# Conditioned graph attention layers followed by a relational graph convolution

A Trainium2 kernel in raw Bass, and a series of changes to it. Each change is traced through the code, then its result is given.

The kernel turns the edge list into per-tile counts with one-hot matmuls and stores the log counts over `SCALE`, or -1e30 where there is no edge, as the attention bias `Lb`. For each of `NB` layers and `NH` heads the tensor engine projects, scores and transposes, the scalar engine applies bias and `Exp`, and the vector engine computes row maxima, reciprocals and the product into `OT`. Layer norms conditioned by `condS` and an MLP follow each attention block. A last phase walks windows of edges, gathers rows of `x1_dram` by indirect DMA and sums them through per-edge coefficients. Each engine runs its own block, and counted semaphores order the engines; `Chain` also makes an engine wait for its own previous instruction.

## The inputs

The reference program's inputs, by name, type and shape:

~~~text
x: float32 [1250, 512]
src: int32 [21250]
dst: int32 [21250]
edge_type_32: int32 [21250]
edge_weight1: float32 [21250, 1]
node_vec1: float32 [1250, 1]
L0_gnn_f_w1: float32 [64, 16]
L0_gnn_f_b1: float32 [16]
L0_gnn_f_w2: float32 [16, 16]
L0_gnn_f_b2: float32 [16]
L0_gnn_s1_w: float32 [4, 16, 512]
L0_gnn_s1_b: float32 [4, 512]
L0_gnn_b1_w: float32 [4, 16, 512]
L0_gnn_b1_b: float32 [4, 512]
L0_gnn_wq: float32 [4, 512, 512]
L0_gnn_bq: float32 [4, 512]
L0_gnn_wk: float32 [4, 512, 512]
L0_gnn_bk: float32 [4, 512]
L0_gnn_wv: float32 [4, 512, 512]
L0_gnn_bv: float32 [4, 512]
L0_gnn_wo: float32 [4, 512, 512]
L0_gnn_bo: float32 [4, 512]
L0_gnn_s2_w: float32 [4, 16, 512]
L0_gnn_s2_b: float32 [4, 512]
L0_gnn_b2_w: float32 [4, 16, 512]
L0_gnn_b2_b: float32 [4, 512]
L0_gnn_m_w1: float32 [4, 512, 512]
L0_gnn_m_b1: float32 [4, 512]
L0_gnn_m_w2: float32 [4, 512, 512]
L0_gnn_m_b2: float32 [4, 512]
L1_gnn_bases: float32 [8, 512, 512]
L1_gnn_w_comp: float32 [32, 8]
L1_gnn_h_bias: float32 [512]
~~~

## The kernel

This version passes the check below. Parts that the changes do not touch are left out, as marked.

~~~python
from contextlib import ExitStack
import math
import concourse.bass as bass
from concourse import mybir
F32 = mybir.dt.float32
BF16 = mybir.dt.bfloat16
F16 = mybir.dt.float16
I32 = mybir.dt.int32
ALU = mybir.AluOpType
ACT = mybir.ActivationFunctionType
AX = mybir.AxisListType
P = 128
ds = bass.ds
COND_PART = [0, 0, 1, 0, 1, 2]
WEIGHT_PART = [0, 1, 0, 2, 1, 0]
NEG = -1.0e30
PAD_DST = 2047
class Chain:
    def __init__(self, eng, sem, base=0):
        self.eng, self.sem, self.base, self.n = eng, sem, base, 0
    def __call__(self, ins):
        ins.then_inc(self.sem, 1)
        self.n += 1
        self.eng.wait_ge(self.sem, self.base + self.n)
def graph_kernel(nc, A, out):
    N, D = A["x"].shape
    E = A["src"].shape[0]
    NB = A["L0_gnn_wq"].shape[0]
    NH = 4
    DH = D // NH
    KC = D // P
    NF = A["L0_gnn_f_w1"].shape[0] // 2
    CD = A["L0_gnn_f_w1"].shape[1]
    NT = 10
    TR = N // NT
    NP = NT // 2
    NR, BS = A["L1_gnn_w_comp"].shape
    assert TR * NT == N and TR <= P and DH == P
    SCALE = float(DH) ** -0.5
    KS = CD + 1
    KK = KS * len(COND_PART)
    HALF = -(-E // (2 * P))
    CH = 2 * HALF
    NPIECE = 8
    CH = -(-CH // NPIECE) * NPIECE
    HALF = CH // 2
    PCH = CH // NPIECE
    CHP = CH + 4
    CW, CU = NT, 2
    WD = P // BS
    JW = -(-TR // WD)
    RW, RU = NT * JW, 4
    CHUNKS = [(o, min(512, N - o)) for o in range(0, N, 512)]
    x_r = A["x"].rearrange("(t p) d -> p t d", p=TR)
    out_r = out.rearrange("(t p) d -> p t d", p=TR)
    with ExitStack() as ctx:
        ctx.enter_context(nc.allow_non_contiguous_dma(reason="short columns of biases and tables"))
        def sb(name, shape, dt=F32):
            return ctx.enter_context(nc.sbuf_tensor(name, shape, dt))
        def sem(name):
            return ctx.enter_context(nc.semaphore(name))
        x1_dram = nc.dram_tensor("x1_dram", (N, D), F32).ap()
        chunk_dram = nc.dram_tensor("chunk_dram", (2, CH), F32).ap()
        stack_dram = nc.dram_tensor("stack_dram", (KK, 6 * NB + 2, D), BF16).ap()
        tabc_dram = nc.dram_tensor("tabc_dram", (CW, 4), I32).ap()
        tabr_dram = nc.dram_tensor("tabr_dram", (RW, 4), I32).ap()
        arena = sb("arena", [P, NT * N + KC * N * 2])
        Lb = arena[0:TR, 0:NT * N].rearrange("p (t n) -> p t n", t=NT)
        yT = arena[:, NT * N:NT * N + KC * N].rearrange("p (k n) -> p k n", k=KC)
        OT = arena[:, NT * N + KC * N:NT * N + 2 * KC * N].rearrange("p (k n) -> p k n", k=KC)
        xs_full = sb("xs", [P, NT, D])
        xs = xs_full[0:TR]
        QT = sb("QT", [P, N])
        KT = sb("KT", [P, N])
        V = sb("V", [P, NT, P])
        work = sb("work", [P, 2 * N + 2 * NT * 2 * TR])
        S = work[:, 0:2 * N].rearrange("p (u n) -> p u n", u=2)
        VT = work[:, N:2 * N]
        PT = work[:, 2 * N:].rearrange("p (b k c) -> p b k c", b=2, k=NT)
# ... lines 80 to 91 left out
        coef = sb("coef", [P, CHP, BS])
        rb = sb("rb", [P, 2, 2 * TR])
        small = sb("small", [P, 128])
        tabc = sb("tabc", [1, 4 * CW + 4], I32)
        tabr = sb("tabr", [1, 4 * RW + 4], I32)
        eps = small[:, 0:1]
        iop = small[:, 1:2]
        mx = small[0:TR, 8:18]
        nmx = small[0:TR, 18:28]
        den = small[0:TR, 28:38]
        rden = small[0:TR, 38:48]
        rrec = small[0:TR, 48:58]
        has = small[0:TR, 58:68]
        st6 = small[0:TR, 68:92].rearrange("p (r c) -> p r c", r=4)
        mv = small[0:TR, 92:100].rearrange("p (r c) -> p r c", r=4)
        sd = small[0:TR, 100:104]
        rstd = small[0:TR, 104:108]
        o = 0
        def take(n):
            nonlocal o
            o += n
            assert o <= work.shape[1]
            return work[:, o - n:o]
        ybuf = take(4 * D).rearrange("p (r d) -> p r d", r=4)
        xnb = take(2 * D).rearrange("p (r d) -> p r d", r=2)
        y2T = take(KC * 2 * TR).rearrange("p (k c) -> p k c", k=KC)
        hT = take(KC * 2 * TR).rearrange("p (k c) -> p k c", k=KC)
        ps = ctx.enter_context(nc.psum_tensor("ps", [P, 8 * 512], F32))
        def bank(b, n=1):
            return ps[:, 512 * b:512 * (b + n)]
# ... lines 122 to 163 left out
        WN = 6 * D
# ... lines 165 to 169 left out
        OS = work[:, 0:N].bitcast(BF16).rearrange("p (b n) -> p b n", b=2)
        OD = work[:, N:N + P].bitcast(BF16).rearrange("p (b n) -> p b n", b=2)
        lnt = work[0:TR, N + P:N + P + N].rearrange("p (t n) -> p t n", t=NT)
        bases = arena[:, 0:BS * KC * D].rearrange("p (b k d) -> p b k d", b=BS, k=KC)
        YT = arena[:, BS * KC * D:BS * KC * D + KC * BS * P].rearrange("p (k b n) -> p k b n", k=KC, b=BS)
        G = work[:, 0:2 * RU * D].rearrange("p (s j d) -> p s j d", s=2, j=RU)
        CO = w3f[:, 0:2 * RU * P].rearrange("p (s j c) -> p s j c", s=2, j=RU)
        Y = w3f[:, 1024:2048].rearrange("p (s d) -> p s d", s=2)
        OH = w3f[:, 2048:2048 + RU * WD].rearrange("p (j c) -> p j c", j=RU)
# ... lines 179 to 183 left out
        names = """edge_in edge_rows edge_cols_ps edge_cols chunk_mm chunk_out chunk_in iotas tri_ready
        win_count win_prefix win_tab tab_out tab_in cond_in cond_emb cond_h1 cond_e cond_h cond_c ct_ready
        csp_ready condS_in wf_in wsp_ready wstack_out coef_in etype_in etype_oh coef_ps coef_done
        oh_ready oh_used cnt_done cnt_free cnt_max cnt_ln bias_done x_in memset_done
        w_in proj proj_ev vt_ps v_ready qk scored negmax exped probs_t pt_ready pv r_ps r_ready rden_ready
        ot_ready mlpw_in stats std y_ready cond_ps ln_t lnT_ready wo_ps x_added w1_ps h_ready
        in_even in_odd fin_x fin_std x1_ready x1_out base_in rg_idx rg_in0 rg_in1 rg_coef rg_used y_ps y_sb y_t yT_sb rel_ps rel_read
        rg_std out_ready out_done0 out_done1 dve_pro dve_piece dve_cnt dve_head dve_ln dve_fin dve_rg dve_rgt pool_pro head_loaded gate"""
        s = {n: sem(n) for n in names.split()}
        block = ctx.enter_context(nc.Block())
# ... lines 194 to 209 left out
        STEPS = mlp_steps()
        LNQ = {}
# ... lines 212 to 215 left out
        NLN = len(LNQ)
        assert NLN % 4 == 0
        def ln_base(i):
            return NT + NLN * i
        def last_in_half(k, u0p, nup):
            return u0p + k + nup * ((k + 255) // 256) + 1
        @block.sync
        def _(sp):
            def load(dst, src, s_, n=None):
                sp.dma_start(dst, src).then_inc(s_, 16)
            sp.wait_ge(s["memset_done"], 1)
            for a, name in enumerate(("src", "dst", "edge_type_32")):
                for h in range(2):
                    lo, hi = h * HALF * P, min(E, (h + 1) * HALF * P)
                    rows = (hi - lo) // P
                    load(erow_i[0:rows, a, h, :], A[name][lo:lo + rows * P].rearrange("(c r) -> c r", r=P), s["edge_in"])
# ... lines 232 to 283 left out
            for p in range(NPIECE):
                lo, hi = p * PCH * P, min(E, (p + 1) * PCH * P)
                if p:
                    sp.wait_ge(s["etype_oh"], p)
# ... lines 288 to 328 left out
        def _(pool):
            ch = Chain(pool, s["pool_pro"])
            ch(pool.memset(erow_i[:, 0], 0))
            ch(pool.memset(erow_i[:, 1], PAD_DST))
            ch(pool.memset(erow_i[:, 2], 0))
            ch(pool.memset(erow[:, 3], 0.0))
            pool.sem_inc(s["memset_done"], 1)
            ch(pool.memset(wf, 0.0))
            pool.sem_inc(s["memset_done"], 1)
            ch(pool.memset(ident[:, :], 0.0))
            ch(pool.memset(tri[:, :], 0.0))
            ch(pool.memset(zeros[:, :], 0.0))
            ch(pool.memset(eps, 1e-5))
            ch(pool.memset(ct, 1.0))
            ch(pool.memset(ed[:, 0], 0.0))
            ch(pool.memset(ed[:, 1], float(PAD_DST)))
            ch(pool.memset(ed[:, 2:4], 0.0))
            ch(pool.memset(off1[0:NF], 0.0))
            ch(pool.memset(off2[0:NF], 0.0))
            ch(pool.memset(off1[NF:2 * NF], 0.25))
            ch(pool.memset(off2[NF:2 * NF], math.pi / 2))
            ch(pool.memset(coef[:, CH:CHP, :], 0.0))
            ch(pool.affine_select(out=ident[:, :], in_=ident[:, :], compare_op=ALU.not_equal, fill=1.0, base=0,
                               pattern=[[-1, P]], channel_multiplier=1))
            ch(pool.affine_select(out=tri[:, :], in_=tri[:, :], compare_op=ALU.is_ge, fill=1.0, base=0,
                               pattern=[[-1, P]], channel_multiplier=1))
            ch(pool.iota(iota16[:, :], [[1, N + 32]], base=0, channel_multiplier=0, allow_small_or_imprecise_dtypes=True))
            ch(pool.iota(tI, [[1, CH]], base=0, channel_multiplier=0, allow_small_or_imprecise_dtypes=True))
            ch(pool.iota(tci[:, 11:12], [[1, 1]], base=0, channel_multiplier=1))
            ch(pool.iota(par[:, :], [[-1, P]], base=2 * P, channel_multiplier=1))
            ch(pool.memset(tabr[0:1, 0:4], 0))
            ch(pool.memset(tabc[0:1, 0:4], 0))
            ch(pool.iota(rel, [[1, 1]], base=0, channel_multiplier=1, allow_small_or_imprecise_dtypes=True))
            ch(pool.iota(fri[0:NF], [[1, 1]], base=1, channel_multiplier=1))
            ch(pool.iota(fri[NF:2 * NF], [[1, 1]], base=1, channel_multiplier=1))
            pool.sem_inc(s["iotas"], 1)
            pool.wait_ge(s["x1_out"], 16 * NT)
            pool.wait_ge(s["tab_in"], 32)
            with pool.Fori(0, RW // 2) as wp:
                for sd_ in range(2):
                    w = 2 * wp + sd_
                    first = pool.value_load(tabr[0:1, ds(4 * w + 4, 1)], min_val=0, max_val=CH)
                    u0 = pool.value_load(tabr[0:1, ds(4 * w + 5, 1)], min_val=0, max_val=RW * (CH // RU + 1))
                    nu = pool.value_load(tabr[0:1, ds(4 * w + 6, 1)], min_val=0, max_val=RW * (CH // RU + 1))
                    u0p = pool.value_load(tabr[0:1, ds(4 * w + 1, 1)], min_val=0, max_val=RW * (CH // RU + 1))
                    nup = pool.value_load(tabr[0:1, ds(4 * w + 2, 1)], min_val=0, max_val=CH // RU + 1)
                    with pool.Fori(0, nu) as k_:
                        c = nc.s_assert_within(first + RU * k_, 0, CH)
                        pool.wait_ge(s["rg_used"], last_in_half(k_, u0p, nup))
                        pool.tensor_copy(idx[:, sd_, :], srci[:, ds(c, RU)]).then_inc(s["rg_idx"], 1)
                        pool.wait_ge(s["rg_idx"], u0 + k_ + 1)
                        pool.sem_inc(s["gate"], 1)
                        for j in range(RU):
                            pool.indirect_dma_start(G[:, sd_, j, :], None, x1_dram,
                                                    bass.IndirectOffsetOnAxis(ap=idx[:, sd_, j:j + 1], axis=0)
                                                    ).then_inc(s["rg_in%d" % sd_], 16)
        def act_lnT(act, n, bk, dst):
            act.wait_ge(s["ln_t"], n + 1)
            act.activation(dst, ps_tt[bk][:, 0:KC * P].rearrange("p (k c) -> p k c", k=KC)[:, :, 0:TR],
                           ACT.Copy).then_inc(s["lnT_ready"], 1)
        @block.scalar
        def _(act):
            act.sem_inc(s["proj_ev"], 1)
            act.wait_ge(s["cond_emb"], 1)
            act.activation(emb, ph, ACT.Sin).then_inc(s["cond_emb"], 1)
            act.wait_ge(s["cond_h1"], 1)
            act.activation(ez, ps_s[0:CD, 0:N], ACT.Exp, bias=nb1, scale=-1.0).then_inc(s["cond_e"], 1)
            with act.Fori(0, CW) as w:
                act.wait_ge(s["cnt_max"], w + 1)
                act.activation(lnt, lnt, ACT.Ln).then_inc(s["cnt_ln"], 1)
            for n in range(NT):
                act.wait_ge(s["stats"], n + 1)
                act.activation(sd[:, n % 4:n % 4 + 1], mv[:, n % 4, 1:2], ACT.Sqrt, bias=eps[0:TR]).then_inc(s["std"], 1)
                act_lnT(act, n, n % 2, yT[:, :, n * TR:(n + 1) * TR])
            with act.Fori(0, NB) as i:
                with act.Fori(0, NH) as h:
                    g = i * NH + h
                    for m, (src, dst) in enumerate(((ps_s, QT), (ps_t, KT), (ps_s, VT))):
                        if m == 0:
                            act.wait_ge(s["w_in"], 96 * g + 96)
                        act.wait_ge(s["proj"], 3 * g + m + 1)
                        act.activation(dst[:, 0:N], src[:, 0:N], ACT.Identity, bias=bqkv[:, m:m + 1]
                                       ).then_inc(s["proj_ev"], 1)
                    for a in range(NT + 3):
                        if a < NT:
                            t = a
                            act.wait_ge(s["negmax"], NT * g + t + 1)
                            act.activation(S[0:TR, t % 2], S[0:TR, t % 2], ACT.Exp, bias=nmx[:, t:t + 1], scale=SCALE,
                                           accum_out=den[:, t:t + 1]).then_inc(s["exped"], 1)
                        if 0 <= a - 1 < NT:
                            t = a - 1
                            q, u = divmod(t, 2)
                            act.wait_ge(s["probs_t"], NT * g + t + 1)
# ... lines 422 to 432 left out
                def std(n):
                    act.wait_ge(s["stats"], nb + n + 1)
                    act.activation(sd[:, (n + NT) % 4:(n + NT) % 4 + 1], mv[:, (n + NT) % 4, 1:2], ACT.Sqrt,
                                   bias=eps[0:TR]).then_inc(s["std"], 1)
# ... lines 437 to 470 left out
                        act.wait_ge(s["y_t"], w + 1)
                        act.wait_ge(s["rel_ps"], T + 1)
                        src = bank(2 + sd_).rearrange("p (k n b) -> p k b n", k=KC, b=BS)
                        for k in range(KC):
                            last = act.activation(YT[:, k, :, ds((2 * jp + sd_) * WD, WD)], src[:, k], ACT.Copy)
                        last.then_inc(s["yT_sb"], 1)
                act.wait_ge(s["rg_std"], 2 * T + 1)
                act.activation(sd[:, 0:1], mv[:, 0, 1:2], ACT.Sqrt, bias=eps[0:TR]).then_inc(s["rg_std"], 1)
        @block.tensor
        def _(pe):
            def mm(o_, l_, r_, start=True, stop=True):
                return pe.matmul(o_, l_, r_, start=start, stop=stop)
            pe.sem_inc(s["oh_used"], 2)
            pe.sem_inc(s["rg_used"], 1)
            pe.sem_inc(s["rel_ps"], 1)
            pe.wait_ge(s["iotas"], 1)
            pe.wait_ge(s["edge_rows"], 1)
            for a in range(4):
                for h in range(2):
                    c = (2 * a + h) * P
                    last = pe.transpose(ps[:, c:c + HALF], erow[:, a, h, :], ident[0:HALF, 0:HALF])
            last.then_inc(s["edge_cols_ps"], 1)
            for k, W in enumerate((CW, RW)):
                pe.wait_ge(s["win_count"], k + 1)
                pe.wait_ge(s["tri_ready"], 1)
                mm(bank(7)[0:W, 4 + k:5 + k], tri2[0:W, 0:W], tc_[0:W, 8 + k:9 + k])
                mm(bank(7)[0:W, k:k + 1], tri[0:W, 0:W], tc_[0:W, 8 + k:9 + k]).then_inc(s["win_prefix"], 1)
            pe.wait_ge(s["cond_in"], 80)
            pe.wait_ge(s["cond_emb"], 2)
            pe.wait_ge(s["edge_cols"], 1)
            for c0, cn in CHUNKS:
# ... lines 502 to 533 left out
            def cond_mm(n, t, j):
                for b, dst in enumerate((ps_sc, ps_bi)):
                    last = mm(dst[0:TR, :], condS[0:KK, t * TR:(t + 1) * TR], stack[0:KK, j + b, :])
                last.then_inc(s["cond_ps"], 1)
            def y_transpose(n, slot, bk):
                pe.wait_ge(s["y_ready"], n + 1)
                for k in range(KC):
                    last = pe.transpose(ps_tt[bk][:, k * P:k * P + TR], ybuf[0:TR, slot, k * P:(k + 1) * P],
                                        ident[0:TR, 0:TR])
                last.then_inc(s["ln_t"], 1)
# ... lines 544 to 552 left out
            with pe.Fori(0, NB) as i:
                with pe.Fori(0, NH) as h:
# ... lines 555 to 557 left out
                    for m, dst in enumerate((ps_s, ps_t, ps_s)):
                        if m == 2:
                            pe.wait_ge(s["proj_ev"], 3 * g + 2)
                        for c0, cn in CHUNKS:
                            for k in range(KC):
                                last = mm(dst[:, c0:c0 + cn], wqkv[:, m, k, :], yT[:, k, c0:c0 + cn], k == 0, k == KC - 1)
                        last.then_inc(s["proj"], 1)
                    pe.wait_ge(s["proj_ev"], 3 * g + 4)
                    for t in range(NT):
                        last = pe.transpose(ps_t3[0:TR, t, :], VT[:, t * TR:(t + 1) * TR], ident[:, :])
                    last.then_inc(s["vt_ps"], 1)
                    for a in range(NT + 3):
# ... lines 570 to 588 left out
                        if 0 <= a - 1 < NT:
# ... lines 590 to 599 left out
                            last.then_inc(s["probs_t"], 1)
                            pe.wait_ge(s["rden_ready"], NT * g + t + 1)
                            if u == 0 and q >= 1:
                                pe.wait_ge(s["r_ready"], NP * g + q)
                            mm(ps_r[:, q % 2, u * TR:(u + 1) * TR], rden[:, t:t + 1].broadcast_to([TR, P]),
                               ident[0:TR, 0:TR]).then_inc(s["r_ps"], 1)
                nb = ln_base(i)
                pe.wait_ge(s["mlpw_in"], 80 * i + 96)
                pe.wait_ge(s["ot_ready"], NP * NH * i + NP * NH)
                def out_mm(n, t, lhs, w, j):
                    if n >= 2:
                        pe.wait_ge(s["x_added"], NLN * i + n - 1)
                    dst = ps_a[n % 2][0:TR, :]
                    mm(dst, condS[0:KK, t * TR:(t + 1) * TR], stack[0:KK, j, :], True, False)
                    for k in range(KC):
                        last = mm(dst, lhs(k), w[:, k, :], False, k == KC - 1)
                    last.then_inc(s["wo_ps"], 1)
# ... lines 617 to 644 left out
            with pe.Fori(0, NT) as T:
                with pe.Fori(0, JW // 2) as jp:
                    for sd_ in range(2):
# ... lines 648 to 653 left out
                        with pe.Fori(0, nu) as k_:
                            pe.wait_ge(s["rg_coef"], u0 + k_ + 2)
                            pe.wait_ge(s["rg_in%d" % sd_], 16 * RU * (p0 + k_ + 1))
                            for j in range(RU):
# ... lines 658 to 667 left out
                for b in range(BS):
                    for k in range(KC):
                        last = mm(bank(4)[0:TR, :], YT[:, k, b, 0:TR], bases[:, b, k, :], b + k == 0,
                                  b == BS - 1 and k == KC - 1)
                last.then_inc(s["rel_ps"], 1)
        @block.vector
        def _(dve):
            ch = Chain(dve, s["dve_pro"])
            dve.sem_inc(s["cnt_free"], 1)
            dve.sem_inc(s["y_sb"], 2)
            dve.sem_inc(s["yT_sb"], 2)
            dve.sem_inc(s["rel_read"], 1)
            dve.sem_inc(s["rg_coef"], 1)
            dve.sem_inc(s["out_done0"], 16)
            dve.sem_inc(s["out_done1"], 16)
            nload = sum(1 + ((min(E, (h + 1) * HALF * P) - h * HALF * P) % P != 0) for h in range(2)) * 4
            dve.wait_ge(s["edge_in"], 16 * nload)
            dve.tensor_copy(erow[:, 0:3], erow_i[:, :]).then_inc(s["edge_rows"], 1)
            dve.wait_ge(s["edge_rows"], 1)
            dve.tensor_reduce(cmm[0:HALF, 0, :], erow[:, 1], AX.X, ALU.min)
            dve.tensor_reduce(cmm[0:HALF, 1, :], erow[:, 1], AX.X, ALU.max).then_inc(s["chunk_mm"], 1)
            dve.wait_ge(s["edge_cols_ps"], 1)
            dve.wait_ge(s["iotas"], 1)
            for a in range(4):
                ch(dve.tensor_copy(ed[:, a, 0:CH].rearrange("p (h c) -> p h c", h=2),
                                   ps[:, 2 * a * P:2 * (a + 1) * P].rearrange("p (h c) -> p h c", c=P)[:, :, 0:HALF]))
            ch(dve.tensor_copy(srci[:, :], ed[:, 0, :]))
            dve.sem_inc(s["edge_cols"], 1)
            ch(dve.tensor_scalar(par[:, :], par[:, :], 1, None, ALU.bitwise_and))
            ch(dve.tensor_copy(tri2[:, :], par[:, :]))
            ch(dve.tensor_scalar(tri2[:, :], tri2[:, :], 0.5, None, ALU.is_lt))
            dve.tensor_tensor(tri2[:, :], tri2[:, :], tri[:, :], ALU.mult).then_inc(s["tri_ready"], 1)
            dve.wait_ge(s["chunk_in"], 32)
            for k, (W, width, unit) in enumerate(((CW, TR, CU), (RW, WD, RU))):
# ... lines 702 to 705 left out
                if k == 0:
                    ch(dve.tensor_scalar(lo, tc_[0:W, 4:5], float(TR), None, ALU.mult))
                else:
                    sh = JW.bit_length() - 1
                    assert 1 << sh == JW
                    ch(dve.tensor_scalar(tci[0:W, 8:9], wi, sh, None, ALU.logical_shift_right))
                    ch(dve.tensor_copy(tc_[0:W, 5:6], tci[0:W, 8:9]))
                    ch(dve.tensor_scalar(tc_[0:W, 5:6], tc_[0:W, 5:6], float(TR - WD * JW), None, ALU.mult))
                    ch(dve.scalar_tensor_tensor(lo, tc_[0:W, 4:5], float(WD), tc_[0:W, 5:6], ALU.mult, ALU.add))
                ch(dve.tensor_scalar(hi, lo, float(width - 1), None, ALU.add))
                ch(dve.tensor_scalar(tA[0:W], cmB[0:W, 1, :], lo, None, ALU.is_ge))
                ch(dve.scalar_tensor_tensor(tA[0:W], cmB[0:W, 0, :], hi, tA[0:W], ALU.is_le, ALU.mult))
                ch(dve.scalar_tensor_tensor(tB[0:W], tA[0:W], -1000.0, tI[0:W], ALU.mult, ALU.add))
                ch(dve.tensor_reduce(first, tB[0:W], AX.X, ALU.min))
                ch(dve.tensor_scalar(first, first, 1000.0, float(CH), ALU.add, ALU.min))
                ch(dve.tensor_scalar(tB[0:W], tI[0:W], 1.0, None, ALU.add))
                ch(dve.tensor_tensor(tB[0:W], tB[0:W], tA[0:W], ALU.mult))
                ch(dve.tensor_reduce(last1, tB[0:W], AX.X, ALU.max))
                ch(dve.tensor_tensor(last1, last1, first, ALU.subtract))
                ch(dve.tensor_scalar(last1, last1, 1.0, float(unit - 1), ALU.max, ALU.add))
                ch(dve.tensor_copy(tci[0:W, 8:9], last1))
                ch(dve.tensor_scalar(tci[0:W, 8:9], tci[0:W, 8:9], unit.bit_length() - 1, None, ALU.logical_shift_right))
                ch(dve.tensor_copy(cnt, tci[0:W, 8:9]))
                dve.sem_inc(s["win_count"], 1)
                dve.wait_ge(s["win_prefix"], k + 1)
                ch(dve.tensor_copy(tc_[0:W, 5:6], bank(7)[0:W, k:k + 1]))
# ... lines 732 to 736 left out
                ch(dve.tensor_copy(tci[0:W, 4 * k + 1:4 * k + 3], tc_[0:W, 5:7]))
                dve.sem_inc(s["win_tab"], 1)
            dve.wait_ge(s["wf_in"], 16 * NB * 10)
            ch(dve.tensor_copy(wsp[:, 0], wf))
# ... lines 741 to 745 left out
            ch(dve.tensor_copy(fr, fri))
            ch(dve.tensor_scalar(fr, fr, 2.0 * math.pi / 16.0, None, ALU.mult))
            ch(dve.tensor_scalar(ph, nlb, fr, None, ALU.mult))
            ch(dve.tensor_scalar(nn, ph, 1.0 / (2.0 * math.pi), off1, ALU.mult, ALU.add))
            magic = 12582912.0
            ch(dve.tensor_scalar(nn, nn, magic, None, ALU.add))
            ch(dve.tensor_scalar(nn, nn, magic, None, ALU.subtract))
            c1 = 6.28125
            c2 = float(int((2 * math.pi - c1) * 2 ** 21)) / 2 ** 21
            c3 = 2 * math.pi - c1 - c2
            for c in (c1, c2, c3):
                ch(dve.scalar_tensor_tensor(ph, nn, -c, ph, ALU.mult, ALU.add))
            ch(dve.tensor_scalar(ph, ph, off2, None, ALU.add))
            ch(dve.tensor_scalar(ph, ph, -3.1415925, 3.1415925, ALU.max, ALU.min))
            ch(dve.tensor_scalar(nb1, fb1, -1.0, None, ALU.mult))
            dve.sem_inc(s["cond_emb"], 1)
            dve.wait_ge(s["cond_e"], 1)
            ch(dve.tensor_scalar(ez, ez, 1.0, None, ALU.add))
            ch(dve.reciprocal(ez, ez))
            dve.scalar_tensor_tensor(hh, ps_s[0:CD, 0:N], fb1, ez, ALU.add, ALU.mult).then_inc(s["cond_h"], 1)
            dve.wait_ge(s["cond_c"], 1)
            dve.tensor_scalar(ct[0:CD], ps_t[0:CD, 0:N], fb2, None, ALU.add).then_inc(s["ct_ready"], 1)
            dve.wait_ge(s["ct_ready"], 1)
            ch(dve.tensor_copy(csp[:, 0], ct))
            ch(dve.tensor_tensor(cr, ct, csp[:, 0], ALU.subtract))
            ch(dve.tensor_copy(csp[:, 1], cr))
            ch(dve.tensor_tensor(cr, cr, csp[:, 1], ALU.subtract))
            dve.tensor_copy(csp[:, 2], cr).then_inc(s["csp_ready"], 1)
            for p in range(NPIECE):
                dve.wait_ge(s["etype_in"], 16 * (p + 1))
                if p:
                    dve.wait_ge(s["coef_ps"], p)
                n = min(E, (p + 1) * PCH * P) - p * PCH * P
                if n < PCH * P:
                    ch(dve.memset(oh32[:, n:PCH * P], 0.0))
                dve.tensor_scalar(oh32[:, 0:n], etb[:, 0:n], rel, None, ALU.is_equal).then_inc(s["etype_oh"], 1)
                dve.wait_ge(s["coef_ps"], p + 1)
                w_ = ed[:, 3, p * PCH:(p + 1) * PCH].unsqueeze(2).broadcast_to([P, PCH, BS])
                dve.tensor_tensor(coef[:, p * PCH:(p + 1) * PCH, :],
                                  bank(6)[:, 0:PCH * BS].rearrange("p (c b) -> p c b", b=BS), w_, ALU.mult
                                  ).then_inc(s["coef_done"], 1)
            dve.wait_ge(s["tab_in"], 32)
            dve.wait_ge(s["wstack_out"], 16 * len(WEIGHT_PART) * (NB + 1))
            with dve.Fori(0, CW) as w:
# ... lines 790 to 792 left out
                with dve.Fori(0, nu) as k_:
                    for j in range(CU):
                        c = nc.s_assert_within(first + CU * k_ + j, 0, CHP - 1)
                        dve.wait_ge(s["oh_used"], 2 * u0 + 2 * k_ + j + 1)
                        dve.tensor_scalar(OS[:, j, :], iota16[:, 0:N], ed[:, 0, ds(c, 1)], None, ALU.is_equal)
                        dve.tensor_scalar(OD[:, j, 0:TR], iota16[:, ds(w * TR, TR)], ed[:, 1, ds(c, 1)], None,
                                          ALU.is_equal).then_inc(s["oh_ready"], 1)
                dve.wait_ge(s["cnt_done"], w + 1)
                cs = ps_s[0:TR, 0:NT * P].rearrange("p (t c) -> p t c", c=P)[:, :, 0:TR]
                Lw = Lb[:, :, ds(w * TR, TR)]
                dve.tensor_scalar(lnt, cs, 1.0, None, ALU.max).then_inc(s["cnt_max"], 1)
                dve.tensor_scalar(Lw, cs, 0.5, NEG, ALU.is_lt, ALU.mult).then_inc(s["cnt_free"], 1)
                dve.wait_ge(s["cnt_ln"], w + 1)
                dve.wait_ge(s["cnt_free"], w + 2)
                dve.scalar_tensor_tensor(Lw, lnt, 1.0 / SCALE, Lw, ALU.mult, ALU.add).then_inc(s["dve_cnt"], 1)
                dve.wait_ge(s["dve_cnt"], w + 1)
            ch(dve.tensor_reduce(has, Lb, AX.X, ALU.max))
            ch(dve.tensor_scalar(has, has, NEG / 2, None, ALU.is_gt))
            dve.sem_inc(s["bias_done"], 1)
            def layer_norm(n, r, t, c, add=None):
                x_ = xs[:, t, :]
                if add is not None:
                    dve.tensor_tensor(x_, x_, add, ALU.add).then_inc(s["x_added"], 1)
                    dve.wait_ge(s["x_added"], c)
                r4, r2 = r % 4, r % 2
                ins = dve.bn_stats(st6[:, r4, :], x_)
                ins.then_inc(s["dve_ln"], 1)
                dve.wait_ge(s["dve_ln"], 5 * n + 1)
                dve.sem_inc(s["gate"], 1)
                dve.bn_aggr(mv[:, r4, :], st6[:, r4, :]).then_inc(s["stats"], 1)
                dve.wait_ge(s["std"], n + 1)
                dve.reciprocal(rstd[:, r4:r4 + 1], sd[:, r4:r4 + 1]).then_inc(s["dve_ln"], 1)
                dve.wait_ge(s["dve_ln"], 5 * n + 2)
                dve.tensor_scalar(xnb[0:TR, r2], x_, mv[:, r4, 0:1], rstd[:, r4:r4 + 1], ALU.subtract, ALU.mult
                                  ).then_inc(s["dve_ln"], 1)
                dve.wait_ge(s["dve_ln"], 5 * n + 3)
                dve.wait_ge(s["cond_ps"], n + 1)
                dve.scalar_tensor_tensor(xnb[0:TR, r2], ps_sc[0:TR, :], 1.0, xnb[0:TR, r2], ALU.add, ALU.mult
                                         ).then_inc(s["dve_ln"], 1)
                dve.wait_ge(s["dve_ln"], 5 * n + 4)
                dve.tensor_tensor(ybuf[0:TR, r4], ps_bi[0:TR, :], xnb[0:TR, r2], ALU.add).then_inc(s["y_ready"], 1)
                dve.sem_inc(s["dve_ln"], 1)
            dve.wait_ge(s["x_in"], 16)
            for n in range(NT):
                if n >= 4:
                    dve.wait_ge(s["ln_t"], n - 3)
                layer_norm(n, n, n, None)
            with dve.Fori(0, NB) as i:
                with dve.Fori(0, NH) as h:
                    g = i * NH + h
                    dve.wait_ge(s["vt_ps"], g + 1)
                    dve.tensor_copy(V[0:TR], ps_t3[0:TR]).then_inc(s["v_ready"], 1)
                    for a in range(NT + 3):
                        if a < NT:
                            t = a
                            dve.wait_ge(s["qk"], NT * g + t + 1)
                            if t >= 2:
                                dve.wait_ge(s["probs_t"], NT * g + t - 1)
                            dve.sem_inc(s["gate"], 1)
                            dve.tensor_tensor_reduce(out=S[0:TR, t % 2], in0=ps_s[0:TR, 0:N], in1=Lb[:, t, :],
                                                     scale=1.0, scalar=-3.0e38, op0=ALU.add, op1=ALU.max,
                                                     accum_out=mx[:, t:t + 1]).then_inc(s["scored"], 1)
                            dve.wait_ge(s["scored"], NT * g + t + 1)
                            dve.tensor_scalar(nmx[:, t:t + 1], mx[:, t:t + 1], -SCALE, None, ALU.mult
                                              ).then_inc(s["negmax"], 1)
                        if 0 <= a - 1 < NT:
                            t = a - 1
                            dve.wait_ge(s["exped"], NT * g + t + 1)
                            dve.reciprocal(rrec[:, t:t + 1], den[:, t:t + 1]).then_inc(s["dve_head"], 1)
                            dve.wait_ge(s["dve_head"], NT * g + t + 1)
                            dve.tensor_tensor(rden[:, t:t + 1], rrec[:, t:t + 1], has[:, t:t + 1], ALU.mult
                                              ).then_inc(s["rden_ready"], 1)
                        if a >= 4 and a % 2 == 0:
                            q = (a - 4) // 2
                            dve.wait_ge(s["pv"], NP * g + q + 1)
                            dve.wait_ge(s["r_ready"], NP * g + q + 1)
                            dve.tensor_tensor(OT[:, ds(h, 1), q * 2 * TR:(q + 1) * 2 * TR].rearrange("p o c -> p (o c)"),
                                              ps_o[:, q % 2, 0:2 * TR], rb[:, q % 2, :], ALU.mult
                                              ).then_inc(s["ot_ready"], 1)
                nb = ln_base(i)
                for st in STEPS:
                    for kind, t in st:
                        if kind in "AD":
                            n = LNQ[kind, t]
                            dve.wait_ge(s["wo_ps"], NLN * i + n + 1)
                            dve.wait_ge(s["ln_t"], nb + n - 3)
                            layer_norm(nb + n, n + NT, t, NLN * i + n + 1, add=ps_a[n % 2][0:TR, :])
            for t in range(NT):
                ch2 = Chain(dve, s["dve_fin"], 4 * t)
                dve.wait_ge(s["in_odd" if t % 2 else "in_even"], 16 * (t // 2 + 1))
                ch2(dve.tensor_tensor(ln0[:, t % 2], xs[:, t, :], x0t[:, t % 2], ALU.add))
                ch2(dve.bn_stats(st6[:, t % 4, :], ln0[:, t % 2]))
                dve.bn_aggr(mv[:, t % 4, :], st6[:, t % 4, :]).then_inc(s["fin_x"], 1)
                dve.wait_ge(s["fin_std"], t + 1)
                ch2(dve.reciprocal(rstd[:, t % 4:t % 4 + 1], sd[:, t % 4:t % 4 + 1]))
                dve.tensor_scalar(xs[:, t, :], ln0[:, t % 2], mv[:, t % 4, 0:1], rstd[:, t % 4:t % 4 + 1],
                                  ALU.subtract, ALU.mult).then_inc(s["x1_ready"], 1)
                dve.sem_inc(s["dve_fin"], 1)
            dve.wait_ge(s["base_in"], 16 * (BS + 1))
            dve.wait_ge(s["x1_ready"], NT)
            with dve.Fori(0, NT // 2) as tp:
                for tu in range(2):
                    T = 2 * tp + tu
                    with dve.Fori(0, JW // 2) as jp:
                        for sd_ in range(2):
# ... lines 898 to 904 left out
                            with dve.Fori(0, nu) as k_:
                                c = nc.s_assert_within(first + RU * k_, 0, CH)
                                dve.wait_ge(s["rg_used"], last_in_half(k_, u0p, nup))
                                dve.wait_ge(s["rg_coef"], u0 + k_ + 1)
                                dve.tensor_tensor(OH, iota16[:, ds(lo, WD)].unsqueeze(1).broadcast_to([P, RU, WD]),
                                                  ed[:, 1, ds(c, RU)].unsqueeze(2).broadcast_to([P, RU, WD]),
                                                  ALU.is_equal).then_inc(s["dve_rg"], 1)
                                dve.wait_ge(s["dve_rg"], u0 + k_ + 1)
                                dve.tensor_tensor(CO[:, sd_].rearrange("p j (n b) -> p j n b", b=BS),
                                                  OH.unsqueeze(3).broadcast_to([P, RU, WD, BS]),
                                                  coef[:, ds(c, RU), :].unsqueeze(2).broadcast_to([P, RU, WD, BS]),
                                                  ALU.mult).then_inc(s["rg_coef"], 1)
                    ch3 = Chain(dve, s["dve_rgt"], 5 * T)
                    dve.wait_ge(s["rel_ps"], T + 2)
                    dve.tensor_tensor(ln0[:, 0], xs[:, ds(T, 1), :].rearrange("p o d -> p (o d)"), bank(4)[0:TR, :],
                                      ALU.add).then_inc(s["rel_read"], 1)
                    dve.wait_ge(s["rel_read"], T + 2)
                    ch3(dve.tensor_tensor(ln0[:, 0], ln0[:, 0], hb, ALU.add))
                    ch3(dve.bn_stats(st6[:, 0, :], ln0[:, 0]))
                    dve.sem_inc(s["gate"], 1)
                    ch3(dve.bn_aggr(mv[:, 0, :], st6[:, 0, :]))
                    dve.sem_inc(s["rg_std"], 1)
                    dve.wait_ge(s["rg_std"], 2 * T + 2)
                    ch3(dve.reciprocal(rstd[:, 0:1], sd[:, 0:1]))
                    dve.wait_ge(s["out_done%d" % tu], 16 * tp + 16)
                    dve.tensor_scalar(fo[:, tu], ln0[:, 0], mv[:, 0, 0:1], rstd[:, 0:1],
                                      ALU.subtract, ALU.mult).then_inc(s["out_ready"], 1)
                    dve.sem_inc(s["dve_rgt"], 1)
_INS = ["x", "src", "dst", "edge_type_32", "edge_weight1", "node_vec1",
        "L0_gnn_f_w1", "L0_gnn_f_b1", "L0_gnn_f_w2", "L0_gnn_f_b2", "L0_gnn_s1_w", "L0_gnn_s1_b", "L0_gnn_b1_w",
# ... lines 935 to 937 left out
def kernel(**inputs):
# ... lines 939 to 943 left out
    for name in _INS:
        a = np.ascontiguousarray(inputs[name])
        arrays["in_" + name] = a
        aps[name] = nc.dram_tensor("in_" + name, a.shape, mybir.dt.from_np(a.dtype), kind="ExternalInput").ap()
    out = nc.dram_tensor("out", inputs["x"].shape, F32, kind="ExternalOutput").ap()
# ... lines 949 to 952 left out
~~~

## The check

Each version is built for the chip and then run in the instruction-level simulator with its race detector on. The run must end, and the outputs must be finite and agree with the reference within bounds. A version can fail by a data race (a PSUM bank conflict among them), a semaphore race, a deadlock, NaN or inf, wrong values, a read of memory that it has not written, or a refusal by the build. The simulator fills memory that was never written with NaN and refuses most reads of bytes that still belong to an earlier tile.

## Change 1, to the kernel above

~~~diff
--- before.py
+++ after.py
@@ -101,7 +101,7 @@
         den = small[0:TR, 28:38]
         rden = small[0:TR, 38:48]
         rrec = small[0:TR, 48:58]
-        has = small[0:TR, 58:68]
+        noedge = small[0:TR, 58:68]
         st6 = small[0:TR, 68:92].rearrange("p (r c) -> p r c", r=4)
         mv = small[0:TR, 92:100].rearrange("p (r c) -> p r c", r=4)
         sd = small[0:TR, 100:104]
@@ -806,8 +806,8 @@
                 dve.wait_ge(s["cnt_free"], w + 2)
                 dve.scalar_tensor_tensor(Lw, lnt, 1.0 / SCALE, Lw, ALU.mult, ALU.add).then_inc(s["dve_cnt"], 1)
                 dve.wait_ge(s["dve_cnt"], w + 1)
-            ch(dve.tensor_reduce(has, Lb, AX.X, ALU.max))
-            ch(dve.tensor_scalar(has, has, NEG / 2, None, ALU.is_gt))
+            ch(dve.tensor_reduce(noedge, Lb, AX.X, ALU.max))
+            ch(dve.tensor_scalar(noedge, noedge, NEG / 2, None, ALU.is_lt))
             dve.sem_inc(s["bias_done"], 1)
             def layer_norm(n, r, t, c, add=None):
                 x_ = xs[:, t, :]
@@ -853,15 +853,15 @@
                                                      scale=1.0, scalar=-3.0e38, op0=ALU.add, op1=ALU.max,
                                                      accum_out=mx[:, t:t + 1]).then_inc(s["scored"], 1)
                             dve.wait_ge(s["scored"], NT * g + t + 1)
-                            dve.tensor_scalar(nmx[:, t:t + 1], mx[:, t:t + 1], -SCALE, None, ALU.mult
+                            dve.tensor_scalar(nmx[:, t:t + 1], mx[:, t:t + 1], -SCALE, 1.0e20, ALU.mult, ALU.min
                                               ).then_inc(s["negmax"], 1)
                         if 0 <= a - 1 < NT:
                             t = a - 1
                             dve.wait_ge(s["exped"], NT * g + t + 1)
-                            dve.reciprocal(rrec[:, t:t + 1], den[:, t:t + 1]).then_inc(s["dve_head"], 1)
+                            dve.tensor_tensor(rrec[:, t:t + 1], den[:, t:t + 1], noedge[:, t:t + 1], ALU.add
+                                              ).then_inc(s["dve_head"], 1)
                             dve.wait_ge(s["dve_head"], NT * g + t + 1)
-                            dve.tensor_tensor(rden[:, t:t + 1], rrec[:, t:t + 1], has[:, t:t + 1], ALU.mult
-                                              ).then_inc(s["rden_ready"], 1)
+                            dve.reciprocal(rden[:, t:t + 1], rrec[:, t:t + 1]).then_inc(s["rden_ready"], 1)
                         if a >= 4 and a % 2 == 0:
                             q = (a - 4) // 2
                             dve.wait_ge(s["pv"], NP * g + q + 1)
~~~

The change replaces the mask `has` with its complement `noedge`, caps `nmx` at 1.0e20, and computes `rden` as the reciprocal of `den` plus `noedge`. Two things are to be checked: whether a row without edges ends with a finite `rden` and a zero contribution to `OT`, and whether a row with edges keeps its former `nmx` and `rden`.

`Lw` becomes -1e30 where the count `cs` is 0, then gains `lnt` over `SCALE`, and ln(max(0, 1)) is 0. A row without edges is -1e30 throughout, below `NEG / 2`, so `noedge` is 1. Its scores vanish beside 1e30 in fp32, `-SCALE * mx` is about 8.8e28, and the `ALU.min` gives `nmx` = 1e20. The `Exp` sees about -8.8e28; the Trainium skill, page "ScalarE: Activation LUTs", applies scale and bias before the lookup and has exp go to 0 far negative. So `S` and `den` are 0, `rrec` is 0 + 1, `rden` is 1, and `OT` receives zero weights times 1.

A row with edges has a count of at least 1, so its maximum of `Lb` is at least 0 and `noedge` is 0. Its `mx` is a score plus a scaled log count, so `-SCALE * mx` lies far below 1e20 and passes the min unchanged. `den + 0` is `den`, and its reciprocal equals the former product with `has` = 1. The wait on `dve_head` still separates the write of `rrec` from its read, and `rden_ready` still rises once per `t`.

Verdict: it passes the check.

Result: the version passed the check.

## Change 2, to the kernel above

This one passes the check and is taken as given; a later change starts from it.

~~~diff
--- before.py
+++ after.py
@@ -818,7 +818,6 @@
                 ins = dve.bn_stats(st6[:, r4, :], x_)
                 ins.then_inc(s["dve_ln"], 1)
                 dve.wait_ge(s["dve_ln"], 5 * n + 1)
-                dve.sem_inc(s["gate"], 1)
                 dve.bn_aggr(mv[:, r4, :], st6[:, r4, :]).then_inc(s["stats"], 1)
                 dve.wait_ge(s["std"], n + 1)
                 dve.reciprocal(rstd[:, r4:r4 + 1], sd[:, r4:r4 + 1]).then_inc(s["dve_ln"], 1)
@@ -842,13 +841,12 @@
                     g = i * NH + h
                     dve.wait_ge(s["vt_ps"], g + 1)
                     dve.tensor_copy(V[0:TR], ps_t3[0:TR]).then_inc(s["v_ready"], 1)
-                    for a in range(NT + 3):
+                    for a in range(NT + 4):
                         if a < NT:
                             t = a
                             dve.wait_ge(s["qk"], NT * g + t + 1)
                             if t >= 2:
                                 dve.wait_ge(s["probs_t"], NT * g + t - 1)
-                            dve.sem_inc(s["gate"], 1)
                             dve.tensor_tensor_reduce(out=S[0:TR, t % 2], in0=ps_s[0:TR, 0:N], in1=Lb[:, t, :],
                                                      scale=1.0, scalar=-3.0e38, op0=ALU.add, op1=ALU.max,
                                                      accum_out=mx[:, t:t + 1]).then_inc(s["scored"], 1)
~~~

## Change 3, to the kernel above

~~~diff
--- before.py
+++ after.py
@@ -406,7 +406,7 @@
                     for m, (src, dst) in enumerate(((ps_s, QT), (ps_t, KT), (ps_s, VT))):
                         if m == 0:
                             act.wait_ge(s["w_in"], 96 * g + 96)
-                        act.wait_ge(s["proj"], 3 * g + m + 1)
+                        act.wait_ge(s["proj"], 3 * g + m + 2)
                         act.activation(dst[:, 0:N], src[:, 0:N], ACT.Identity, bias=bqkv[:, m:m + 1]
                                        ).then_inc(s["proj_ev"], 1)
                     for a in range(NT + 3):
@@ -480,6 +480,7 @@
         def _(pe):
             def mm(o_, l_, r_, start=True, stop=True):
                 return pe.matmul(o_, l_, r_, start=start, stop=stop)
+            pe.sem_inc(s["proj"], 1)
             pe.sem_inc(s["oh_used"], 2)
             pe.sem_inc(s["rg_used"], 1)
             pe.sem_inc(s["rel_ps"], 1)
~~~

The change has the tensor engine increment `proj` once at its start and raises the scalar engine's wait on `proj` by one. Two things are to be checked: whether each wait for `3 * g + m + 2` is met only once the matmuls for that `g` and `m` are complete, and whether every other wait on `proj` is still correct with the count one higher.

`proj` now starts at 1, raised by the tensor engine ahead of its matmuls. Each pass over `m` adds one on its last matmul, three per `g`. Before the matmuls of `g` and `m` are complete the count is at most `3 * g + m + 1`; their completion makes it `3 * g + m + 2`, the number awaited. For `g` = 0 and `m` = 0 the starting 1 does not meet 2. The Trainium skill, page "TensorE: Matmul & The Clock Gate", states that matmuls complete in program order, so the last one covers all chunks and `k`.

The projections land in `ps_s` and `ps_t`, and the `ACT.Identity` that reads them sits behind the raised wait. What follows those reads is counted by `proj_ev`, which starts at 1 and rises once per activation. The rewrite of `ps_s` at `m == 2` waits for `3 * g + 2`, reached by the activation of `m` = 0. The transposes of `VT` wait for `3 * g + 4`, reached by that of `m` = 2. `bqkv` is read by the activation too, so `proj_ev` also rises after that read. None of these counts gains from the extra `proj`, and no other printed line waits on `proj`.

Verdict: it passes the check.

Result: the version passed the check.

## Change 4, on top of change 2

~~~diff
--- before.py
+++ after.py
@@ -677,7 +677,6 @@
             dve.sem_inc(s["y_sb"], 2)
             dve.sem_inc(s["yT_sb"], 2)
             dve.sem_inc(s["rel_read"], 1)
-            dve.sem_inc(s["rg_coef"], 1)
             dve.sem_inc(s["out_done0"], 16)
             dve.sem_inc(s["out_done1"], 16)
             nload = sum(1 + ((min(E, (h + 1) * HALF * P) - h * HALF * P) % P != 0) for h in range(2)) * 4
@@ -757,8 +756,8 @@
                 ch(dve.scalar_tensor_tensor(ph, nn, -c, ph, ALU.mult, ALU.add))
             ch(dve.tensor_scalar(ph, ph, off2, None, ALU.add))
             ch(dve.tensor_scalar(ph, ph, -3.1415925, 3.1415925, ALU.max, ALU.min))
+            dve.sem_inc(s["cond_emb"], 1)
             ch(dve.tensor_scalar(nb1, fb1, -1.0, None, ALU.mult))
-            dve.sem_inc(s["cond_emb"], 1)
             dve.wait_ge(s["cond_e"], 1)
             ch(dve.tensor_scalar(ez, ez, 1.0, None, ALU.add))
             ch(dve.reciprocal(ez, ez))
@@ -847,6 +846,7 @@
                             dve.wait_ge(s["qk"], NT * g + t + 1)
                             if t >= 2:
                                 dve.wait_ge(s["probs_t"], NT * g + t - 1)
+                            dve.sem_inc(s["gate"], 1)
                             dve.tensor_tensor_reduce(out=S[0:TR, t % 2], in0=ps_s[0:TR, 0:N], in1=Lb[:, t, :],
                                                      scale=1.0, scalar=-3.0e38, op0=ALU.add, op1=ALU.max,
                                                      accum_out=mx[:, t:t + 1]).then_inc(s["scored"], 1)
~~~

The change drops the vector engine's initial increment of `rg_coef`, moves the increment of `cond_emb` above the write of `nb1`, and restores the `gate` increment before `tensor_tensor_reduce`. Two things are to be checked: whether the waits on `rg_coef` in the vector and tensor engines can all be met by the remaining increments, and whether the `Exp` into `ez` reads `nb1` only after its write.

In the version it starts from, `rg_coef` begins at 1 and each `tensor_tensor` into `CO` adds one. The vector engine waits for `u0 + k_ + 1` ahead of that instruction, and the tensor engine for `u0 + k_ + 2` behind it. In the first window `u0` is 0, and `last1` is raised to at least 1 before the shift, so a first unit exists. Without the initial count it needs 1, while the increment stands behind the same wait: the vector engine would block itself. That loop comes after all layers, so the conditioning stage runs earlier.

There the `Exp` takes `bias=nb1` behind `cond_h1`, and the tensor engine reaches that stage behind `cond_emb` at 2, one of them the `Sin`'s. The vector engine now gives its count before `ch(dve.tensor_scalar(nb1, fb1, -1.0, None, ALU.mult))`. That write raises only `dve_pro`, for the vector engine's own wait. The following `dve.wait_ge(s["cond_e"], 1)` is met by the `Exp` itself, so no later vector signal can precede it. The scalar engine's read of `nb1` races with the write, and this fault is met first.

Verdict: it fails with a data race.

Result: the version failed with a data race.

~~~text
RaceCondition: Single-core race (core 0)
READ(w3) without proper synchronization with prior op WRITE(w3) which is DVE instruction #74, but this READ is only synchronized with DVE instructions through #73.
Prior Instruction I-2756 : DVE TensorScalarPtr out=[dt.float32@w3_set+417:[[6144, 16], [1, 1]]] in=[dt.float32@w3_set+416:[[6144, 16], [1, 1]], -1] op0=AluOpType.mult reverse0=False op1=AluOpType.bypass reverse1=False apply_transpose=False is_tensor_scalar_addr=False is_scalar_tensor_tensor=False is_tensor_tensor_scan=False negate_second_output=False  update:S[dve_pro]++1
Current Instruction I-666 : ACT Activation wait:S[cond_h1]>=1 out=[dt.float32@arena_set+20000:[[22500, 16], [1, 1250]]] in=[dt.float32@ps_set:[[4096, 16], [1, 1250]], dt.float32@w3_set+417:[[6144, 16], [1, 1]], -1, 0] func=ActivationFunctionType.Exp  update:S[cond_e]++1
~~~
